# A change to a kernel

A Trainium2 kernel in Tile for eight cores. Each change is traced through the code before it is run; then its result is given, and at the end why.

## The inputs

From the reference program:

~~~python
kernel_name = 'mk_adj_resnorm_d2_adj_r2_ab6372'
~~~

The reference program's inputs, by name, type and shape, before any split over the cores:

~~~text
x: bfloat16 [16, 512, 256]
adj: bfloat16 [16, 512, 512]
nodemask: bfloat16 [16, 512]
L0_gnn_W1: bfloat16 [512, 256]
L0_gnn_b1: bfloat16 [512]
L0_gnn_gamma: bfloat16 [512]
L0_gnn_beta: bfloat16 [512]
L0_gnn_W2: bfloat16 [256, 512]
L0_gnn_b2: bfloat16 [256]
L1_gnn_Wqk: bfloat16 [256, 512]
L1_gnn_Wv: bfloat16 [256, 256]
~~~

## The kernel

This version passes the check below.

~~~python
from concourse import bass, mybir
from concourse.libnrt import PhysicalAddress, logical_to_physical_core_id, get_dma_mask_from_physical
from concourse.masks import make_identity
BF = mybir.dt.bfloat16
F32 = mybir.dt.float32
OP = mybir.AluOpType
ACT = mybir.ActivationFunctionType
AX = mybir.AxisListType
LN_EPS = 1e-5
NS = 2
def input_shard_spec():
    s8 = ("core_a", "core_b", "hbm")
    return {
        "x": (s8, None, None),
        "adj": (s8, None, None),
        "nodemask": (s8, None),
    }
def kernel(tc, ins, outs):
    nc = tc.nc
    x_d, adj_d, mask_d = ins["x"], ins["adj"], ins["nodemask"]
    W1_d, b1_d, gam_d, bet_d = ins["L0_gnn_W1"], ins["L0_gnn_b1"], ins["L0_gnn_gamma"], ins["L0_gnn_beta"]
    W2_d, b2_d = ins["L0_gnn_W2"], ins["L0_gnn_b2"]
    Wqk_d, Wv_d = ins["L1_gnn_Wqk"], ins["L1_gnn_Wv"]
    out_d = outs[0]
    with (
        tc.sbuf_pool(name="const", bufs=1) as cp,
        tc.sbuf_pool(name="work", bufs=2) as wp,
        tc.psum_pool(name="ps", bufs=6) as pp,
        tc.psum_pool(name="pst", bufs=2) as pt,
    ):
        nc.scalar.preload_act_table_set("natural_log_exp_and_others")
        adj_t, x_t, w_t, m_t, mB_t = [], [], [], [], []
        for n in range(NS):
            a = cp.tile([128, 4, 512], BF, name=f"adj{n}")
            adj_t.append(a)
            x_t.append(cp.tile([128, 4, 256], BF, name=f"x{n}"))
            w_t.append(cp.tile([128, 4], BF, name=f"w{n}"))
            m_t.append(cp.tile([128, 4], BF, name=f"m{n}"))
            mB_t.append(cp.tile([128, 512], BF, name=f"mB{n}"))
        W1n = cp.tile([128, 4, 256], BF, name="W1n")
        W2n = cp.tile([128, 2, 512], BF, name="W2n")
        Wqkn = cp.tile([128, 2, 512], BF, name="Wqkn")
        Wvn = cp.tile([128, 2, 256], BF, name="Wvn")
        b1c = cp.tile([128, 4], BF, name="b1c")
        gamB = cp.tile([128, 512], BF, name="gamB")
        betB = cp.tile([128, 512], BF, name="betB")
        b2B = cp.tile([128, 256], BF, name="b2B")
        def rows(ap):
            return ap.rearrange("(p t) d -> p t d", t=4)
        def load_adj(n):
            src = rows(adj_d[n])
            for t in range(4):
                eng = nc.sync if t % 2 == 0 else nc.scalar
                eng.dma_start(out=adj_t[n][:, t, :], in_=src[:, t, :])
        load_adj(0)
        nc.gpsimd.dma_start(out=w_t[0][:], in_=adj_d[0, 0, :].rearrange("(p k) -> p k", k=4))
        nc.sync.dma_start(out=x_t[0][:], in_=rows(x_d[0]))
        nc.scalar.dma_start(out=W1n[:], in_=rows(W1_d[:, :]))
        nc.sync.dma_start(out=W2n[:], in_=W2_d[:, :].rearrange("(o p) h -> p o h", p=128))
        nc.gpsimd.dma_start(out=b1c[:], in_=b1_d[:].rearrange("(p t) -> p t", t=4))
        nc.sync.dma_start(out=gamB[:], in_=gam_d[:].partition_broadcast(128))
        nc.sync.dma_start(out=betB[:], in_=bet_d[:].partition_broadcast(128))
        nc.sync.dma_start(out=b2B[:], in_=b2_d[:].partition_broadcast(128))
        nc.sync.dma_start(out=Wqkn[:], in_=Wqk_d[:, :].rearrange("(o p) a -> p o a", p=128))
        nc.sync.dma_start(out=Wvn[:], in_=Wv_d[:, :].rearrange("(o p) a -> p o a", p=128))
        for n in range(NS):
            nc.gpsimd.dma_start(out=m_t[n][:], in_=mask_d[n].rearrange("(p t) -> p t", t=4))
            nc.gpsimd.dma_start(out=mB_t[n][:], in_=mask_d[n].partition_broadcast(128))
        load_adj(1)
        nc.sync.dma_start(out=x_t[1][:], in_=rows(x_d[1]))
        nc.gpsimd.dma_start(out=w_t[1][:], in_=adj_d[1, 0, :].rearrange("(p k) -> p k", k=4))
        identf = cp.tile([128, 128], F32, name="identf")
        make_identity(nc, identf[:])
        ident = cp.tile([128, 128], BF, name="ident")
        nc.vector.tensor_copy(ident[:], identf[:])
        onesb = cp.tile([128, 128], BF, name="onesb")
        nc.vector.memset(onesb[:], 1.0)
        onesf = cp.tile([128, 128], F32, name="onesf")
        nc.vector.memset(onesf[:], 1.0)
        epsc = cp.tile([128, 1], F32, name="epsc")
        nc.vector.memset(epsc[:], LN_EPS)
        W1T = cp.tile([128, 2, 512], BF, name="W1T")
        W2cT = cp.tile([128, 4, 256], BF, name="W2cT")
        Mm = cp.tile([128, 2, 256], BF, name="Mm")
        tB = cp.tile([128, 256], F32, name="tB")
        b1f = cp.tile([128, 4], F32, name="b1f")
        def transposes(dst_ps, pairs):
            for col, src in pairs:
                nc.tensor.transpose(dst_ps[:, col:col + 128], src, ident[:])
        def prep_w1():
            nc.vector.tensor_copy(b1f[:], b1c[:])
            ps = pt.tile([128, 1024], BF, name="tr")
            transposes(ps, [(kd * 512 + t * 128, W1n[:, t, kd * 128:(kd + 1) * 128]) for kd in range(2) for t in range(4)])
            nc.scalar.copy(W1T[:].rearrange("p a b -> p (a b)"), ps[:])
        def prep_w2():
            W2g = cp.tile([128, 2, 512], F32, name="W2g")
            W2c = cp.tile([128, 2, 512], BF, name="W2c")
            junk = cp.tile([128, 512], BF, name="junk")
            sm = cp.tile([128, 8], F32, name="w2sm")
            for o in range(2):
                nc.vector.scalar_tensor_tensor(W2g[:, o, :], W2n[:, o, :], 1.0, gamB[:], OP.mult, OP.mult, accum_out=sm[:, o:o + 1])
                nc.vector.scalar_tensor_tensor(junk[:], W2n[:, o, :], 1.0, betB[:], OP.mult, OP.mult, accum_out=sm[:, 2 + o:3 + o])
            nc.vector.tensor_scalar_mul(sm[:, 4:6], sm[:, 0:2], 1.0 / 512)
            for o in range(2):
                nc.vector.tensor_scalar(W2c[:, o, :], W2g[:, o, :], sm[:, 4 + o:5 + o], None, OP.subtract)
            ps = pt.tile([128, 1024], BF, name="tr")
            W2cv = W2c[:].rearrange("p o (q t) -> p o t q", t=4)
            transposes(ps, [(t * 256 + o * 128, W2cv[:, o, t, :]) for t in range(4) for o in range(2)])
            nc.scalar.copy(W2cT[:].rearrange("p a b -> p (a b)"), ps[:])
            dg = cp.tile([128, 2, 128], F32, name="tdg")
            tps = pp.tile([128, 512], F32, name="mm")
            for o in range(2):
                nc.vector.tensor_scalar_mul(dg[:, o, :], identf[:], sm[:, 2 + o:3 + o])
                nc.tensor.matmul(tps[:, o * 128:(o + 1) * 128], lhsT=onesf[:], rhs=dg[:, o, :], start=True, stop=True)
            nc.vector.tensor_copy(tB[:], tps[:, 0:256])
        def prep_m():
            WT = cp.tile([128, 4, 256], BF, name="WT")
            ps = pt.tile([128, 1024], BF, name="tr")
            transposes(ps, [(ab * 256 + o * 128, Wqkn[:, o, ab * 128:(ab + 1) * 128]) for ab in range(4) for o in range(2)])
            nc.scalar.copy(WT[:].rearrange("p a b -> p (a b)"), ps[:])
            mp = pp.tile([128, 512], F32, name="mm")
            for o in range(2):
                for a in range(2):
                    nc.tensor.matmul(mp[:, o * 256:(o + 1) * 256], lhsT=WT[:, a, o * 128:(o + 1) * 128], rhs=WT[:, 2 + a, :], start=(a == 0), stop=(a == 1))
            nc.scalar.copy(Mm[:].rearrange("p a b -> p (a b)"), mp[:])
        def rstd_of(dst, var):
            nc.scalar.activation(dst, var, ACT.Ln, bias=epsc[:])
            nc.scalar.activation(dst, dst, ACT.Exp, scale=-0.5)
        outb = []
        def sample(n):
            adj, x, w, m, mB = adj_t[n], x_t[n], w_t[n], m_t[n], mB_t[n]
            H = wp.tile([128, 4, 512], BF, name="H")
            for t in range(4):
                nc.vector.tensor_scalar(H[:, t, :], adj[:, t, :], 0.0, None, OP.not_equal)
            adjm = wp.tile([128, 4, 512], BF, name="adjm")
            for t in range(4):
                nc.gpsimd.tensor_tensor(adjm[:, t, :], adj[:, t, :], mB[:], OP.mult)
            x2b = wp.tile([128, 4, 256], BF, name="x2b")
            HT = wp.tile([128, 4, 512], BF, name="HT")
            HTB = wp.tile([128, 4, 512], BF, name="HTB")
            Be = wp.tile([128, 4], F32, name="Be")
            Hv = H[:].rearrange("p t (q k) -> p t k q", k=4)
            for kk in range(2):
                ps = pt.tile([128, 1024], BF, name="tr")
                transposes(ps, [(k2 * 512 + t * 128, Hv[:, t, kk * 2 + k2, :]) for k2 in range(2) for t in range(4)])
                for k2 in range(2):
                    k = kk * 2 + k2
                    nc.scalar.activation(HT[:, k, :], ps[:, k2 * 512:(k2 + 1) * 512], ACT.Copy, accum_out=Be[:, k:k + 1])
            Ber = wp.tile([128, 4], F32, name="Ber")
            nc.vector.tensor_scalar_max(Ber[:], Be[:], 1.0)
            nc.vector.reciprocal(Ber[:], Ber[:])
            for k in range(4):
                nc.vector.tensor_scalar_mul(HTB[:, k, :], HT[:, k, :], Ber[:, k:k + 1])
            dps = pp.tile([128, 512], F32, name="mm")
            for t in range(4):
                for k in range(4):
                    nc.tensor.matmul(dps[:, t:t + 1], lhsT=HT[:, k, t * 128:(t + 1) * 128], rhs=w[:, k:k + 1], start=(k == 0), stop=(k == 3))
            D = wp.tile([128, 4], F32, name="D")
            Dm = wp.tile([128, 4], F32, name="Dm")
            nc.vector.tensor_scalar(Dm[:], dps[:, 0:4], 0.0, None, OP.is_gt)
            nc.vector.tensor_scalar_max(D[:], dps[:, 0:4], 1e-30)
            nc.vector.reciprocal(D[:], D[:])
            nc.vector.tensor_tensor(D[:], D[:], Dm[:], OP.mult)
            Dg = wp.tile([128, 4, 128], BF, name="Dg")
            for t in range(4):
                nc.vector.tensor_scalar_mul(Dg[:, t, :], ident[:], D[:, t:t + 1])
            dbp = pp.tile([128, 512], F32, name="mm")
            for t in range(4):
                nc.tensor.matmul(dbp[:, t * 128:(t + 1) * 128], lhsT=onesb[:], rhs=Dg[:, t, :], start=True, stop=True)
            DB = wp.tile([128, 512], F32, name="DB")
            nc.scalar.copy(DB[:], dbp[:])
            A = wp.tile([128, 4, 512], BF, name="A")
            for i in range(4):
                aps = pp.tile([128, 512], F32, name="mm")
                for k in range(4):
                    nc.tensor.matmul(aps[:, 0:512 - 128 * i], lhsT=HTB[:, k, i * 128:(i + 1) * 128], rhs=HT[:, k, i * 128:512], start=(k == 0), stop=(k == 3))
                if i % 2 == 0:
                    nc.vector.tensor_copy(A[:, i, i * 128:512], aps[:, 0:512 - 128 * i])
                else:
                    nc.scalar.copy(A[:, i, i * 128:512], aps[:, 0:512 - 128 * i])
            for i in range(1, 4):
                ps = pt.tile([128, 1024], BF, name="tr")
                transposes(ps, [(j * 128, A[:, j, i * 128:(i + 1) * 128]) for j in range(i)])
                nc.vector.tensor_copy(A[:, i, 0:i * 128], ps[:, 0:i * 128])
            zT = wp.tile([128, 2, 512], BF, name="zT")
            for o in range(2):
                zps = pp.tile([128, 512], F32, name="mm")
                for c in range(4):
                    nc.tensor.matmul(zps[:], lhsT=x[:, c, o * 128:(o + 1) * 128], rhs=A[:, c, :], start=(c == 0), stop=(c == 3))
                nc.vector.tensor_tensor(zT[:, o, :], zps[:], DB[:], OP.mult)
            hT = wp.tile([128, 4, 512], BF, name="hT")
            hq = wp.tile([128, 4, 512], BF, name="hq")
            for t in range(4):
                hps = pp.tile([128, 512], F32, name="mm")
                for o in range(2):
                    nc.tensor.matmul(hps[:], lhsT=W1T[:, o, t * 128:(t + 1) * 128], rhs=zT[:, o, :], start=(o == 0), stop=(o == 1))
                nc.scalar.activation(hT[:, t, :], hps[:], ACT.Relu, bias=b1f[:, t:t + 1])
                nc.gpsimd.tensor_tensor(hq[:, t, :], hT[:, t, :], hT[:, t, :], OP.mult)
            for t in range(4):
                nc.vector.scalar_tensor_tensor(x2b[:, t, :], x[:, t, :], 2.0, b2B[:], OP.mult, OP.add)
            sps = pp.tile([128, 512], F32, name="mm")
            for ct in range(4):
                for t in range(4):
                    nc.tensor.matmul(sps[:, ct:ct + 1], lhsT=hT[:, t, ct * 128:(ct + 1) * 128], rhs=onesb[:, 0:1], start=(t == 0), stop=(t == 3))
                for t in range(4):
                    nc.tensor.matmul(sps[:, 4 + ct:5 + ct], lhsT=hq[:, t, ct * 128:(ct + 1) * 128], rhs=onesb[:, 0:1], start=(t == 0), stop=(t == 3))
            st = wp.tile([128, 8], F32, name="st")
            nc.vector.tensor_scalar_mul(st[:], sps[:, 0:8], 1.0 / 512)
            var = wp.tile([128, 4], F32, name="var")
            nc.vector.tensor_tensor(var[:], st[:, 0:4], st[:, 0:4], OP.mult)
            nc.vector.tensor_tensor(var[:], st[:, 4:8], var[:], OP.subtract)
            nc.vector.tensor_scalar_max(var[:], var[:], 0.0)
            rs = wp.tile([128, 4], F32, name="rs")
            rstd_of(rs[:], var[:])
            xw = wp.tile([128, 4, 256], BF, name="xw")
            for ct in range(4):
                wps = pp.tile([128, 512], F32, name="mm")
                for t in range(4):
                    nc.tensor.matmul(wps[:, 0:256], lhsT=hT[:, t, ct * 128:(ct + 1) * 128], rhs=W2cT[:, t, :], start=(t == 0), stop=(t == 3))
                nc.vector.scalar_tensor_tensor(xw[:, ct, :], wps[:, 0:256], rs[:, ct:ct + 1], tB[:], OP.mult, OP.add)
            r = wp.tile([128, 4, 256], F32, name="r")
            bst = wp.tile([128, 4, 6], F32, name="bst")
            mv = wp.tile([128, 4, 2], F32, name="mv")
            for ct in range(4):
                yps = pp.tile([128, 512], F32, name="mm")
                for c in range(4):
                    nc.tensor.matmul(yps[:, 0:256], lhsT=A[:, c, ct * 128:(ct + 1) * 128], rhs=xw[:, c, :], start=(c == 0), stop=(c == 3))
                nc.vector.scalar_tensor_tensor(r[:, ct, :], yps[:, 0:256], D[:, ct:ct + 1], x2b[:, ct, :], OP.mult, OP.add)
                nc.vector.bn_stats(bst[:, ct, :], r[:, ct, :])
                nc.vector.bn_aggr(mv[:, ct, :], bst[:, ct, :])
            rs1 = wp.tile([128, 4], F32, name="rs1")
            rstd_of(rs1[:], mv[:, :, 1])
            x1 = wp.tile([128, 4, 256], BF, name="x1")
            for ct in range(4):
                nc.vector.tensor_scalar(x1[:, ct, :], r[:, ct, :], mv[:, ct, 0:1], rs1[:, ct:ct + 1], OP.subtract, OP.mult)
            x1T = wp.tile([128, 2, 512], BF, name="x1T")
            ps = pt.tile([128, 1024], BF, name="tr")
            transposes(ps, [(o * 512 + t * 128, x1[:, t, o * 128:(o + 1) * 128]) for t in range(4) for o in range(2)])
            nc.scalar.copy(x1T[:, 0, :], ps[:, 0:512])
            nc.vector.tensor_copy(x1T[:, 1, :], ps[:, 512:1024])
            y2T = wp.tile([128, 2, 512], BF, name="y2T")
            for o in range(2):
                yps = pp.tile([128, 512], F32, name="mm")
                for q in range(2):
                    nc.tensor.matmul(yps[:], lhsT=Mm[:, q, o * 128:(o + 1) * 128], rhs=x1T[:, q, :], start=(q == 0), stop=(q == 1))
                nc.scalar.copy(y2T[:, o, :], yps[:])
            wv = wp.tile([128, 4], F32, name="wv")
            junk2 = wp.tile([128, 512], BF, name="junk2")
            for t in range(4):
                sp = pp.tile([128, 512], F32, name="mm")
                for o in range(2):
                    nc.tensor.matmul(sp[:], lhsT=y2T[:, o, t * 128:(t + 1) * 128], rhs=x1T[:, o, :], start=(o == 0), stop=(o == 1))
                nc.vector.scalar_tensor_tensor(
                    junk2[:].rearrange("p (a b) -> p a b", a=4), sp[:].rearrange("p (a b) -> p a b", a=4), 1.0 / 16.0,
                    adjm[:, t, :].rearrange("p (q k) -> p k q", k=4), OP.mult, OP.mult, accum_out=wv[:, t:t + 1])
            nc.vector.tensor_tensor(wv[:], wv[:], m[:], OP.mult)
            v = []
            for h in range(2):
                vp = pp.tile([128, 512], F32, name="mm")
                for t2 in range(2):
                    t = h * 2 + t2
                    for o in range(2):
                        nc.tensor.matmul(vp[:, t2 * 256:(t2 + 1) * 256], lhsT=x1T[:, o, t * 128:(t + 1) * 128], rhs=Wvn[:, o, :], start=(o == 0), stop=(o == 1))
                v.append(vp)
            sm = wp.tile([128, 16], F32, name="sm")
            nc.vector.reduce_max(sm[:, 0:1], wv[:], AX.X)
            mps = pt.tile([128, 512], F32, name="tr")
            nc.tensor.transpose(mps[0:1, 0:128], sm[:, 0:1], identf[:])
            nc.vector.reduce_max(sm[0:1, 1:2], mps[0:1, 0:128], AX.X)
            mps2 = pt.tile([128, 512], F32, name="tr")
            nc.tensor.matmul(mps2[:, 0:1], lhsT=onesf[0:1, :], rhs=sm[0:1, 1:2], start=True, stop=True)
            nc.vector.tensor_scalar_mul(sm[:, 2:3], mps2[:, 0:1], -1.0)
            e = wp.tile([128, 4], F32, name="e")
            nc.scalar.activation(e[:], wv[:], ACT.Exp, bias=sm[:, 2:3], accum_out=sm[:, 3:4])
            mps3 = pt.tile([128, 512], F32, name="tr")
            nc.tensor.matmul(mps3[:, 0:1], lhsT=onesf[:], rhs=sm[:, 3:4], start=True, stop=True)
            nc.vector.reciprocal(sm[:, 4:5], mps3[:, 0:1])
            nc.vector.tensor_scalar_mul(e[:], e[:], sm[:, 4:5])
            r2 = wp.tile([128, 4, 256], F32, name="r2")
            bst2 = wp.tile([128, 4, 6], F32, name="bst2")
            mv2 = wp.tile([128, 4, 2], F32, name="mv2")
            for t in range(4):
                nc.vector.scalar_tensor_tensor(r2[:, t, :], v[t // 2][:, (t % 2) * 256:(t % 2 + 1) * 256], e[:, t:t + 1], x1[:, t, :], OP.mult, OP.add)
                nc.vector.bn_stats(bst2[:, t, :], r2[:, t, :])
                nc.vector.bn_aggr(mv2[:, t, :], bst2[:, t, :])
            rs2 = wp.tile([128, 4], F32, name="rs2")
            rstd_of(rs2[:], mv2[:, :, 1])
            ob = cp.tile([128, 4, 256], BF, name=f"ob{n}")
            for t in range(4):
                nc.vector.tensor_scalar(ob[:, t, :], r2[:, t, :], mv2[:, t, 0:1], rs2[:, t:t + 1], OP.subtract, OP.mult)
            outb.append(ob)
        recv = [cp.tile([128, 8, 1024], BF, name=f"recv{n}") for n in range(NS)]
        def arms(fn):
            for arm in tc.SwitchCoreId([mybir.EngineType.Pool, mybir.EngineType.SP]):
                rank = arm.logical % 8
                base = arm.logical - rank
                node = arm.node_id_4
                ph = [logical_to_physical_core_id(base + q, node, trn_type="TRN2") for q in range(8)]
                fn(arm, rank, ph, node)
        prep_w1()
        prep_w2()
        prep_m()
        sample(0)
        sample(1)
        with tc.collective(replica_groups=[list(range(8))], shared_outs=[r[:] for r in recv], sems=NS) as cc:
            for n in range(NS):
                def body(arm, rank, ph, node, n=n):
                    if rank == 0:
                        tot = sum(bin(get_dma_mask_from_physical(ph[q], ph[0])).count("1") for q in range(1, 8))
                        if n == 0:
                            cc.wait_entry_barrier(synchronizes=[recv[0][:], recv[1][:]])
                        ov = out_d[:, :, :].rearrange("(r s) (p t) d -> s p r (t d)", s=2, t=4)[n]
                        nc.sync.dma_start(out=ov[:, 0, :], in_=outb[n][:].rearrange("p t d -> p (t d)"))
                        cc.wait_inc(cc.sems[n], tot, acquire=[recv[n][:]])
                        nc.sync.dma_start(out=ov[:, 1:8, :], in_=recv[n][:, 1:8, :])
                    else:
                        pa = PhysicalAddress.from_phys(ph[0], node_id=node)
                        cc.remote_dma(recv[n][:, rank, :], outb[n][:].rearrange("p t d -> p (t d)"), remote_sem=cc.sems[n],
                                      pid=pa.pnc, routing_id=pa.rid, dma_engine_mask=get_dma_mask_from_physical(arm.pa.phys, ph[0]))
                arms(body)
~~~

## The check

Each version is built for the chip and then run in the instruction-level simulator with its race detector on. The run must end, and the outputs must be finite and agree with the reference within bounds. A version can fail by a data race, a semaphore race, a deadlock, NaN or inf, wrong values, a read of memory that it has not written, or a refusal by the build. The simulator fills memory that was never written with NaN and refuses most reads of bytes that still belong to an earlier tile. Tile gives a tile its slot at its first write; tiles of one tag take their slots in the order in which the code first writes them, while other ready work may be reordered; a deadlock over slots is found when the kernel is built.

## Change 1, to the kernel above

~~~diff
--- before.py
+++ after.py
@@ -24,15 +24,26 @@
     out_d = outs[0]
     with (
         tc.sbuf_pool(name="const", bufs=1) as cp,
-        tc.sbuf_pool(name="work", bufs=2) as wp,
+        tc.sbuf_pool(name="work", bufs=1) as wp,
         tc.psum_pool(name="ps", bufs=6) as pp,
-        tc.psum_pool(name="pst", bufs=2) as pt,
+        tc.psum_pool(name="psv", bufs=2) as pv,
     ):
         nc.scalar.preload_act_table_set("natural_log_exp_and_others")
+        warm = cp.tile([128, 512], BF, name="warm")
+        nc.vector.memset(warm[:], 0.0)
+        ident = cp.tile([128, 128], BF, name="ident")
+        make_identity(nc, ident[:])
+        identf = cp.tile([128, 128], F32, name="identf")
+        make_identity(nc, identf[:])
+        onesb = cp.tile([128, 128], BF, name="onesb")
+        nc.vector.memset(onesb[:], 1.0)
+        onesf = cp.tile([128, 128], F32, name="onesf")
+        nc.vector.memset(onesf[:], 1.0)
+        epsc = cp.tile([128, 1], F32, name="epsc")
+        nc.vector.memset(epsc[:], LN_EPS)
         adj_t, x_t, w_t, m_t, mB_t = [], [], [], [], []
         for n in range(NS):
-            a = cp.tile([128, 4, 512], BF, name=f"adj{n}")
-            adj_t.append(a)
+            adj_t.append(cp.tile([128, 4, 512], BF, name=f"adj{n}"))
             x_t.append(cp.tile([128, 4, 256], BF, name=f"x{n}"))
             w_t.append(cp.tile([128, 4], BF, name=f"w{n}"))
             m_t.append(cp.tile([128, 4], BF, name=f"m{n}"))
@@ -49,76 +60,71 @@
             return ap.rearrange("(p t) d -> p t d", t=4)
         def load_adj(n):
             src = rows(adj_d[n])
-            for t in range(4):
-                eng = nc.sync if t % 2 == 0 else nc.scalar
-                eng.dma_start(out=adj_t[n][:, t, :], in_=src[:, t, :])
+            nc.sync.dma_start(out=adj_t[n][:, 0:2, :], in_=src[:, 0:2, :])
+            nc.scalar.dma_start(out=adj_t[n][:, 2:4, :], in_=src[:, 2:4, :])
         load_adj(0)
+        load_adj(1)
         nc.gpsimd.dma_start(out=w_t[0][:], in_=adj_d[0, 0, :].rearrange("(p k) -> p k", k=4))
+        nc.gpsimd.dma_start(out=w_t[1][:], in_=adj_d[1, 0, :].rearrange("(p k) -> p k", k=4))
+        nc.gpsimd.dma_start(out=b1c[:], in_=b1_d[:].rearrange("(p t) -> p t", t=4))
+        nc.sync.dma_start(out=W1n[:], in_=rows(W1_d[:, :]))
         nc.sync.dma_start(out=x_t[0][:], in_=rows(x_d[0]))
-        nc.scalar.dma_start(out=W1n[:], in_=rows(W1_d[:, :]))
+        nc.sync.dma_start(out=x_t[1][:], in_=rows(x_d[1]))
         nc.sync.dma_start(out=W2n[:], in_=W2_d[:, :].rearrange("(o p) h -> p o h", p=128))
-        nc.gpsimd.dma_start(out=b1c[:], in_=b1_d[:].rearrange("(p t) -> p t", t=4))
         nc.sync.dma_start(out=gamB[:], in_=gam_d[:].partition_broadcast(128))
         nc.sync.dma_start(out=betB[:], in_=bet_d[:].partition_broadcast(128))
         nc.sync.dma_start(out=b2B[:], in_=b2_d[:].partition_broadcast(128))
         nc.sync.dma_start(out=Wqkn[:], in_=Wqk_d[:, :].rearrange("(o p) a -> p o a", p=128))
         nc.sync.dma_start(out=Wvn[:], in_=Wv_d[:, :].rearrange("(o p) a -> p o a", p=128))
         for n in range(NS):
-            nc.gpsimd.dma_start(out=m_t[n][:], in_=mask_d[n].rearrange("(p t) -> p t", t=4))
-            nc.gpsimd.dma_start(out=mB_t[n][:], in_=mask_d[n].partition_broadcast(128))
-        load_adj(1)
-        nc.sync.dma_start(out=x_t[1][:], in_=rows(x_d[1]))
-        nc.gpsimd.dma_start(out=w_t[1][:], in_=adj_d[1, 0, :].rearrange("(p k) -> p k", k=4))
-        identf = cp.tile([128, 128], F32, name="identf")
-        make_identity(nc, identf[:])
-        ident = cp.tile([128, 128], BF, name="ident")
-        nc.vector.tensor_copy(ident[:], identf[:])
-        onesb = cp.tile([128, 128], BF, name="onesb")
-        nc.vector.memset(onesb[:], 1.0)
-        onesf = cp.tile([128, 128], F32, name="onesf")
-        nc.vector.memset(onesf[:], 1.0)
-        epsc = cp.tile([128, 1], F32, name="epsc")
-        nc.vector.memset(epsc[:], LN_EPS)
+            nc.sync.dma_start(out=mB_t[n][:], in_=mask_d[n].partition_broadcast(128))
+            nc.sync.dma_start(out=m_t[n][:], in_=mask_d[n].rearrange("(p t) -> p t", t=4))
         W1T = cp.tile([128, 2, 512], BF, name="W1T")
         W2cT = cp.tile([128, 4, 256], BF, name="W2cT")
         Mm = cp.tile([128, 2, 256], BF, name="Mm")
         tB = cp.tile([128, 256], F32, name="tB")
         b1f = cp.tile([128, 4], F32, name="b1f")
+        def pst():
+            return pp.tile([128, 1024], BF, name="tr", tag="mm")
+        def psf():
+            return pp.tile([128, 512], F32, name="mm", tag="mm")
         def transposes(dst_ps, pairs):
             for col, src in pairs:
                 nc.tensor.transpose(dst_ps[:, col:col + 128], src, ident[:])
         def prep_w1():
+            ps = pst()
+            transposes(ps, [(kd * 512 + t * 128, W1n[:, t, kd * 128:(kd + 1) * 128]) for kd in range(2) for t in range(4)])
+            nc.vector.tensor_copy(W1T[:].rearrange("p a b -> p (a b)"), ps[:])
             nc.vector.tensor_copy(b1f[:], b1c[:])
-            ps = pt.tile([128, 1024], BF, name="tr")
-            transposes(ps, [(kd * 512 + t * 128, W1n[:, t, kd * 128:(kd + 1) * 128]) for kd in range(2) for t in range(4)])
-            nc.scalar.copy(W1T[:].rearrange("p a b -> p (a b)"), ps[:])
-        def prep_w2():
-            W2g = cp.tile([128, 2, 512], F32, name="W2g")
-            W2c = cp.tile([128, 2, 512], BF, name="W2c")
-            junk = cp.tile([128, 512], BF, name="junk")
-            sm = cp.tile([128, 8], F32, name="w2sm")
-            for o in range(2):
-                nc.vector.scalar_tensor_tensor(W2g[:, o, :], W2n[:, o, :], 1.0, gamB[:], OP.mult, OP.mult, accum_out=sm[:, o:o + 1])
-                nc.vector.scalar_tensor_tensor(junk[:], W2n[:, o, :], 1.0, betB[:], OP.mult, OP.mult, accum_out=sm[:, 2 + o:3 + o])
-            nc.vector.tensor_scalar_mul(sm[:, 4:6], sm[:, 0:2], 1.0 / 512)
-            for o in range(2):
-                nc.vector.tensor_scalar(W2c[:, o, :], W2g[:, o, :], sm[:, 4 + o:5 + o], None, OP.subtract)
-            ps = pt.tile([128, 1024], BF, name="tr")
+        W2g = cp.tile([128, 2, 512], F32, name="W2g")
+        W2c = cp.tile([128, 2, 512], BF, name="W2c")
+        junk = cp.tile([128, 512], BF, name="junk")
+        w2s = cp.tile([128, 8], F32, name="w2sm")
+        def prep_w2a():
+            for o in range(2):
+                nc.vector.scalar_tensor_tensor(W2g[:, o, :], W2n[:, o, :], 1.0, gamB[:], OP.mult, OP.mult, accum_out=w2s[:, o:o + 1])
+                nc.vector.scalar_tensor_tensor(junk[:], W2n[:, o, :], 1.0, betB[:], OP.mult, OP.mult, accum_out=w2s[:, 2 + o:3 + o])
+            nc.vector.tensor_scalar_mul(w2s[:, 4:6], w2s[:, 0:2], 1.0 / 512)
+            for o in range(2):
+                nc.vector.tensor_scalar(W2c[:, o, :], W2g[:, o, :], w2s[:, 4 + o:5 + o], None, OP.subtract)
+        def prep_w2b():
+            ps = pst()
             W2cv = W2c[:].rearrange("p o (q t) -> p o t q", t=4)
             transposes(ps, [(t * 256 + o * 128, W2cv[:, o, t, :]) for t in range(4) for o in range(2)])
             nc.scalar.copy(W2cT[:].rearrange("p a b -> p (a b)"), ps[:])
             dg = cp.tile([128, 2, 128], F32, name="tdg")
-            tps = pp.tile([128, 512], F32, name="mm")
-            for o in range(2):
-                nc.vector.tensor_scalar_mul(dg[:, o, :], identf[:], sm[:, 2 + o:3 + o])
+            tps = psf()
+            for o in range(2):
+                nc.gpsimd.tensor_scalar(dg[:, o, :], identf[:], w2s[:, 2 + o:3 + o], 1.0, OP.mult, OP.mult)
                 nc.tensor.matmul(tps[:, o * 128:(o + 1) * 128], lhsT=onesf[:], rhs=dg[:, o, :], start=True, stop=True)
-            nc.vector.tensor_copy(tB[:], tps[:, 0:256])
-        def prep_m():
-            WT = cp.tile([128, 4, 256], BF, name="WT")
-            ps = pt.tile([128, 1024], BF, name="tr")
+            nc.scalar.copy(tB[:], tps[:, 0:256])
+        WT = cp.tile([128, 4, 256], BF, name="WT")
+        def prep_ma():
+            ps = pst()
             transposes(ps, [(ab * 256 + o * 128, Wqkn[:, o, ab * 128:(ab + 1) * 128]) for ab in range(4) for o in range(2)])
             nc.scalar.copy(WT[:].rearrange("p a b -> p (a b)"), ps[:])
-            mp = pp.tile([128, 512], F32, name="mm")
+        def prep_mb():
+            mp = psf()
             for o in range(2):
                 for a in range(2):
                     nc.tensor.matmul(mp[:, o * 256:(o + 1) * 256], lhsT=WT[:, a, o * 128:(o + 1) * 128], rhs=WT[:, 2 + a, :], start=(a == 0), stop=(a == 1))
@@ -127,127 +133,150 @@
             nc.scalar.activation(dst, var, ACT.Ln, bias=epsc[:])
             nc.scalar.activation(dst, dst, ACT.Exp, scale=-0.5)
         outb = []
+        for n in range(NS):
+            outb.append(cp.tile([128, 4, 256], BF, name=f"ob{n}"))
+        def norm_tile(dst, src, mv, rs, nb, t):
+            if t % 2 == 0:
+                nc.vector.tensor_scalar(dst, src, mv[:, t, 0:1], rs[:, t:t + 1], OP.subtract, OP.mult)
+            else:
+                nc.scalar.activation(dst, src, ACT.Identity, scale=rs[:, t:t + 1], bias=nb[:, t:t + 1])
         def sample(n):
             adj, x, w, m, mB = adj_t[n], x_t[n], w_t[n], m_t[n], mB_t[n]
-            H = wp.tile([128, 4, 512], BF, name="H")
-            for t in range(4):
-                nc.vector.tensor_scalar(H[:, t, :], adj[:, t, :], 0.0, None, OP.not_equal)
-            adjm = wp.tile([128, 4, 512], BF, name="adjm")
-            for t in range(4):
-                nc.gpsimd.tensor_tensor(adjm[:, t, :], adj[:, t, :], mB[:], OP.mult)
-            x2b = wp.tile([128, 4, 256], BF, name="x2b")
-            HT = wp.tile([128, 4, 512], BF, name="HT")
-            HTB = wp.tile([128, 4, 512], BF, name="HTB")
-            Be = wp.tile([128, 4], F32, name="Be")
+            def T(shape, dt, name):
+                return wp.tile(shape, dt, name=f"{name}_{n}")
+            H = T([128, 4, 512], BF, "H")
+            for t in (0, 2):
+                nc.vector.tensor_scalar(H[:, t:t + 2, :], adj[:, t:t + 2, :], 0.0, None, OP.not_equal)
+            HT = T([128, 4, 512], BF, "HT")
+            HTB = T([128, 4, 512], BF, "HTB")
+            Be = T([128, 4], F32, "Be")
+            Ber = T([128, 4], F32, "Ber")
             Hv = H[:].rearrange("p t (q k) -> p t k q", k=4)
             for kk in range(2):
-                ps = pt.tile([128, 1024], BF, name="tr")
+                ps = pst()
                 transposes(ps, [(k2 * 512 + t * 128, Hv[:, t, kk * 2 + k2, :]) for k2 in range(2) for t in range(4)])
-                for k2 in range(2):
-                    k = kk * 2 + k2
-                    nc.scalar.activation(HT[:, k, :], ps[:, k2 * 512:(k2 + 1) * 512], ACT.Copy, accum_out=Be[:, k:k + 1])
-            Ber = wp.tile([128, 4], F32, name="Ber")
+                k = kk * 2
+                nc.scalar.activation(HT[:, k, :], ps[:, 0:512], ACT.Copy, accum_out=Be[:, k:k + 1])
+                nc.vector.tensor_scalar(HT[:, k + 1, :], ps[:, 512:1024], 1.0, 0.0, OP.mult, OP.add, accum_out=Be[:, k + 1:k + 2])
             nc.vector.tensor_scalar_max(Ber[:], Be[:], 1.0)
             nc.vector.reciprocal(Ber[:], Ber[:])
             for k in range(4):
                 nc.vector.tensor_scalar_mul(HTB[:, k, :], HT[:, k, :], Ber[:, k:k + 1])
-            dps = pp.tile([128, 512], F32, name="mm")
+            yield
+            dps = psf()
             for t in range(4):
                 for k in range(4):
                     nc.tensor.matmul(dps[:, t:t + 1], lhsT=HT[:, k, t * 128:(t + 1) * 128], rhs=w[:, k:k + 1], start=(k == 0), stop=(k == 3))
-            D = wp.tile([128, 4], F32, name="D")
-            Dm = wp.tile([128, 4], F32, name="Dm")
+            D = T([128, 4], F32, "D")
+            Dm = T([128, 4], F32, "Dm")
             nc.vector.tensor_scalar(Dm[:], dps[:, 0:4], 0.0, None, OP.is_gt)
             nc.vector.tensor_scalar_max(D[:], dps[:, 0:4], 1e-30)
             nc.vector.reciprocal(D[:], D[:])
             nc.vector.tensor_tensor(D[:], D[:], Dm[:], OP.mult)
-            Dg = wp.tile([128, 4, 128], BF, name="Dg")
-            for t in range(4):
-                nc.vector.tensor_scalar_mul(Dg[:, t, :], ident[:], D[:, t:t + 1])
-            dbp = pp.tile([128, 512], F32, name="mm")
-            for t in range(4):
-                nc.tensor.matmul(dbp[:, t * 128:(t + 1) * 128], lhsT=onesb[:], rhs=Dg[:, t, :], start=True, stop=True)
-            DB = wp.tile([128, 512], F32, name="DB")
-            nc.scalar.copy(DB[:], dbp[:])
-            A = wp.tile([128, 4, 512], BF, name="A")
+            Dg = T([128, 4, 128], BF, "Dg")
+            for t in range(4):
+                nc.gpsimd.tensor_scalar(Dg[:, t, :], ident[:], D[:, t:t + 1], 1.0, OP.mult, OP.mult)
+            A = T([128, 4, 512], BF, "A")
             for i in range(4):
-                aps = pp.tile([128, 512], F32, name="mm")
+                aps = psf()
                 for k in range(4):
                     nc.tensor.matmul(aps[:, 0:512 - 128 * i], lhsT=HTB[:, k, i * 128:(i + 1) * 128], rhs=HT[:, k, i * 128:512], start=(k == 0), stop=(k == 3))
-                if i % 2 == 0:
-                    nc.vector.tensor_copy(A[:, i, i * 128:512], aps[:, 0:512 - 128 * i])
-                else:
-                    nc.scalar.copy(A[:, i, i * 128:512], aps[:, 0:512 - 128 * i])
+                nc.scalar.copy(A[:, i, i * 128:512], aps[:, 0:512 - 128 * i])
+            yield
+            dbp = psf()
+            for t in range(4):
+                nc.tensor.matmul(dbp[:, t * 128:(t + 1) * 128], lhsT=onesb[:], rhs=Dg[:, t, :], start=True, stop=True)
+            ps = pst()
+            off = [0, 0, 128, 384]
             for i in range(1, 4):
-                ps = pt.tile([128, 1024], BF, name="tr")
-                transposes(ps, [(j * 128, A[:, j, i * 128:(i + 1) * 128]) for j in range(i)])
-                nc.vector.tensor_copy(A[:, i, 0:i * 128], ps[:, 0:i * 128])
-            zT = wp.tile([128, 2, 512], BF, name="zT")
-            for o in range(2):
-                zps = pp.tile([128, 512], F32, name="mm")
+                transposes(ps, [(off[i] + j * 128, A[:, j, i * 128:(i + 1) * 128]) for j in range(i)])
+                nc.vector.tensor_copy(A[:, i, 0:i * 128], ps[:, off[i]:off[i] + i * 128])
+            DB = T([128, 512], F32, "DB")
+            nc.scalar.copy(DB[:], dbp[:])
+            adjm = T([128, 4, 512], BF, "adjm")
+            yield
+            zT = T([128, 2, 512], BF, "zT")
+            for o in range(2):
+                zps = psf()
                 for c in range(4):
                     nc.tensor.matmul(zps[:], lhsT=x[:, c, o * 128:(o + 1) * 128], rhs=A[:, c, :], start=(c == 0), stop=(c == 3))
                 nc.vector.tensor_tensor(zT[:, o, :], zps[:], DB[:], OP.mult)
-            hT = wp.tile([128, 4, 512], BF, name="hT")
-            hq = wp.tile([128, 4, 512], BF, name="hq")
-            for t in range(4):
-                hps = pp.tile([128, 512], F32, name="mm")
+            x2b = T([128, 4, 256], BF, "x2b")
+            nc.gpsimd.tensor_tensor(x2b[:], x[:], x[:], OP.add)
+            nc.gpsimd.tensor_tensor(x2b[:], x2b[:], b2B[:].unsqueeze(1).to_broadcast([128, 4, 256]), OP.add)
+            for t in range(4):
+                nc.gpsimd.tensor_tensor(adjm[:, t, :], adj[:, t, :], mB[:], OP.mult)
+            yield
+            hT = T([128, 4, 512], BF, "hT")
+            hq = T([128, 4, 512], BF, "hq")
+            for t in range(4):
+                hps = psf()
                 for o in range(2):
                     nc.tensor.matmul(hps[:], lhsT=W1T[:, o, t * 128:(t + 1) * 128], rhs=zT[:, o, :], start=(o == 0), stop=(o == 1))
                 nc.scalar.activation(hT[:, t, :], hps[:], ACT.Relu, bias=b1f[:, t:t + 1])
-                nc.gpsimd.tensor_tensor(hq[:, t, :], hT[:, t, :], hT[:, t, :], OP.mult)
-            for t in range(4):
-                nc.vector.scalar_tensor_tensor(x2b[:, t, :], x[:, t, :], 2.0, b2B[:], OP.mult, OP.add)
-            sps = pp.tile([128, 512], F32, name="mm")
+                nc.vector.tensor_tensor(hq[:, t, :], hT[:, t, :], hT[:, t, :], OP.mult)
+            yield
+            wps = []
             for ct in range(4):
+                wps.append(psf())
                 for t in range(4):
-                    nc.tensor.matmul(sps[:, ct:ct + 1], lhsT=hT[:, t, ct * 128:(ct + 1) * 128], rhs=onesb[:, 0:1], start=(t == 0), stop=(t == 3))
-                for t in range(4):
-                    nc.tensor.matmul(sps[:, 4 + ct:5 + ct], lhsT=hq[:, t, ct * 128:(ct + 1) * 128], rhs=onesb[:, 0:1], start=(t == 0), stop=(t == 3))
-            st = wp.tile([128, 8], F32, name="st")
+                    nc.tensor.matmul(wps[ct][:, 0:256], lhsT=hT[:, t, ct * 128:(ct + 1) * 128], rhs=W2cT[:, t, :], start=(t == 0), stop=(t == 3))
+                if ct == 1:
+                    sps = psf()
+                    for c2 in range(4):
+                        for t in range(4):
+                            nc.tensor.matmul(sps[:, c2:c2 + 1], lhsT=hT[:, t, c2 * 128:(c2 + 1) * 128], rhs=onesb[:, 0:1], start=(t == 0), stop=(t == 3))
+                        for t in range(4):
+                            nc.tensor.matmul(sps[:, 4 + c2:5 + c2], lhsT=hq[:, t, c2 * 128:(c2 + 1) * 128], rhs=onesb[:, 0:1], start=(t == 0), stop=(t == 3))
+            st = T([128, 8], F32, "st")
             nc.vector.tensor_scalar_mul(st[:], sps[:, 0:8], 1.0 / 512)
-            var = wp.tile([128, 4], F32, name="var")
+            var = T([128, 4], F32, "var")
             nc.vector.tensor_tensor(var[:], st[:, 0:4], st[:, 0:4], OP.mult)
             nc.vector.tensor_tensor(var[:], st[:, 4:8], var[:], OP.subtract)
             nc.vector.tensor_scalar_max(var[:], var[:], 0.0)
-            rs = wp.tile([128, 4], F32, name="rs")
+            rs = T([128, 4], F32, "rs")
             rstd_of(rs[:], var[:])
-            xw = wp.tile([128, 4, 256], BF, name="xw")
+            xw = T([128, 4, 256], BF, "xw")
             for ct in range(4):
-                wps = pp.tile([128, 512], F32, name="mm")
-                for t in range(4):
-                    nc.tensor.matmul(wps[:, 0:256], lhsT=hT[:, t, ct * 128:(ct + 1) * 128], rhs=W2cT[:, t, :], start=(t == 0), stop=(t == 3))
-                nc.vector.scalar_tensor_tensor(xw[:, ct, :], wps[:, 0:256], rs[:, ct:ct + 1], tB[:], OP.mult, OP.add)
-            r = wp.tile([128, 4, 256], F32, name="r")
-            bst = wp.tile([128, 4, 6], F32, name="bst")
-            mv = wp.tile([128, 4, 2], F32, name="mv")
+                nc.vector.scalar_tensor_tensor(xw[:, ct, :], wps[ct][:, 0:256], rs[:, ct:ct + 1], tB[:], OP.mult, OP.add)
+            yield
+            r = T([128, 4, 256], F32, "r")
+            bst = T([128, 4, 6], F32, "bst")
+            mv = T([128, 4, 2], F32, "mv")
+            rs1 = T([128, 4], F32, "rs1")
+            nb1 = T([128, 4], F32, "nb1")
+            x1 = T([128, 4, 256], BF, "x1")
             for ct in range(4):
-                yps = pp.tile([128, 512], F32, name="mm")
+                yps = psf()
                 for c in range(4):
                     nc.tensor.matmul(yps[:, 0:256], lhsT=A[:, c, ct * 128:(ct + 1) * 128], rhs=xw[:, c, :], start=(c == 0), stop=(c == 3))
                 nc.vector.scalar_tensor_tensor(r[:, ct, :], yps[:, 0:256], D[:, ct:ct + 1], x2b[:, ct, :], OP.mult, OP.add)
                 nc.vector.bn_stats(bst[:, ct, :], r[:, ct, :])
                 nc.vector.bn_aggr(mv[:, ct, :], bst[:, ct, :])
-            rs1 = wp.tile([128, 4], F32, name="rs1")
-            rstd_of(rs1[:], mv[:, :, 1])
-            x1 = wp.tile([128, 4, 256], BF, name="x1")
-            for ct in range(4):
-                nc.vector.tensor_scalar(x1[:, ct, :], r[:, ct, :], mv[:, ct, 0:1], rs1[:, ct:ct + 1], OP.subtract, OP.mult)
-            x1T = wp.tile([128, 2, 512], BF, name="x1T")
-            ps = pt.tile([128, 1024], BF, name="tr")
+                if ct % 2 == 1:
+                    sl = slice(ct - 1, ct + 1)
+                    rstd_of(rs1[:, sl], mv[:, sl, 1])
+                    nc.vector.scalar_tensor_tensor(nb1[:, sl], mv[:, sl, 0], -1.0, rs1[:, sl], OP.mult, OP.mult)
+                    for t in (ct - 1, ct):
+                        norm_tile(x1[:, t, :], r[:, t, :], mv, rs1, nb1, t)
+            yield
+            x1T = T([128, 2, 512], BF, "x1T")
+            ps = pst()
             transposes(ps, [(o * 512 + t * 128, x1[:, t, o * 128:(o + 1) * 128]) for t in range(4) for o in range(2)])
             nc.scalar.copy(x1T[:, 0, :], ps[:, 0:512])
             nc.vector.tensor_copy(x1T[:, 1, :], ps[:, 512:1024])
-            y2T = wp.tile([128, 2, 512], BF, name="y2T")
-            for o in range(2):
-                yps = pp.tile([128, 512], F32, name="mm")
+            yield
+            y2T = T([128, 2, 512], BF, "y2T")
+            for o in range(2):
+                yps = psf()
                 for q in range(2):
                     nc.tensor.matmul(yps[:], lhsT=Mm[:, q, o * 128:(o + 1) * 128], rhs=x1T[:, q, :], start=(q == 0), stop=(q == 1))
                 nc.scalar.copy(y2T[:, o, :], yps[:])
-            wv = wp.tile([128, 4], F32, name="wv")
-            junk2 = wp.tile([128, 512], BF, name="junk2")
-            for t in range(4):
-                sp = pp.tile([128, 512], F32, name="mm")
+            yield
+            wv = T([128, 4], F32, "wv")
+            junk2 = T([128, 512], BF, "junk2")
+            for t in range(4):
+                sp = psf()
                 for o in range(2):
                     nc.tensor.matmul(sp[:], lhsT=y2T[:, o, t * 128:(t + 1) * 128], rhs=x1T[:, o, :], start=(o == 0), stop=(o == 1))
                 nc.vector.scalar_tensor_tensor(
@@ -256,39 +285,43 @@
             nc.vector.tensor_tensor(wv[:], wv[:], m[:], OP.mult)
             v = []
             for h in range(2):
-                vp = pp.tile([128, 512], F32, name="mm")
+                vp = pv.tile([128, 512], F32, name="v", tag="v")
                 for t2 in range(2):
                     t = h * 2 + t2
                     for o in range(2):
                         nc.tensor.matmul(vp[:, t2 * 256:(t2 + 1) * 256], lhsT=x1T[:, o, t * 128:(t + 1) * 128], rhs=Wvn[:, o, :], start=(o == 0), stop=(o == 1))
                 v.append(vp)
-            sm = wp.tile([128, 16], F32, name="sm")
+            yield
+            sm = T([128, 16], F32, "sm")
             nc.vector.reduce_max(sm[:, 0:1], wv[:], AX.X)
-            mps = pt.tile([128, 512], F32, name="tr")
+            mps = psf()
             nc.tensor.transpose(mps[0:1, 0:128], sm[:, 0:1], identf[:])
             nc.vector.reduce_max(sm[0:1, 1:2], mps[0:1, 0:128], AX.X)
-            mps2 = pt.tile([128, 512], F32, name="tr")
+            mps2 = psf()
             nc.tensor.matmul(mps2[:, 0:1], lhsT=onesf[0:1, :], rhs=sm[0:1, 1:2], start=True, stop=True)
             nc.vector.tensor_scalar_mul(sm[:, 2:3], mps2[:, 0:1], -1.0)
-            e = wp.tile([128, 4], F32, name="e")
+            e = T([128, 4], F32, "e")
             nc.scalar.activation(e[:], wv[:], ACT.Exp, bias=sm[:, 2:3], accum_out=sm[:, 3:4])
-            mps3 = pt.tile([128, 512], F32, name="tr")
+            mps3 = psf()
             nc.tensor.matmul(mps3[:, 0:1], lhsT=onesf[:], rhs=sm[:, 3:4], start=True, stop=True)
             nc.vector.reciprocal(sm[:, 4:5], mps3[:, 0:1])
             nc.vector.tensor_scalar_mul(e[:], e[:], sm[:, 4:5])
-            r2 = wp.tile([128, 4, 256], F32, name="r2")
-            bst2 = wp.tile([128, 4, 6], F32, name="bst2")
-            mv2 = wp.tile([128, 4, 2], F32, name="mv2")
+            r2 = T([128, 4, 256], F32, "r2")
+            bst2 = T([128, 4, 6], F32, "bst2")
+            mv2 = T([128, 4, 2], F32, "mv2")
+            rs2 = T([128, 4], F32, "rs2")
+            nb2 = T([128, 4], F32, "nb2")
             for t in range(4):
                 nc.vector.scalar_tensor_tensor(r2[:, t, :], v[t // 2][:, (t % 2) * 256:(t % 2 + 1) * 256], e[:, t:t + 1], x1[:, t, :], OP.mult, OP.add)
                 nc.vector.bn_stats(bst2[:, t, :], r2[:, t, :])
                 nc.vector.bn_aggr(mv2[:, t, :], bst2[:, t, :])
-            rs2 = wp.tile([128, 4], F32, name="rs2")
-            rstd_of(rs2[:], mv2[:, :, 1])
-            ob = cp.tile([128, 4, 256], BF, name=f"ob{n}")
-            for t in range(4):
-                nc.vector.tensor_scalar(ob[:, t, :], r2[:, t, :], mv2[:, t, 0:1], rs2[:, t:t + 1], OP.subtract, OP.mult)
-            outb.append(ob)
+                if t % 2 == 1:
+                    sl = slice(t - 1, t + 1)
+                    rstd_of(rs2[:, sl], mv2[:, sl, 1])
+                    nc.vector.scalar_tensor_tensor(nb2[:, sl], mv2[:, sl, 0], -1.0, rs2[:, sl], OP.mult, OP.mult)
+                    for q in (t - 1, t):
+                        norm_tile(outb[n][:, q, :], r2[:, q, :], mv2, rs2, nb2, q)
+            yield
         recv = [cp.tile([128, 8, 1024], BF, name=f"recv{n}") for n in range(NS)]
         def arms(fn):
             for arm in tc.SwitchCoreId([mybir.EngineType.Pool, mybir.EngineType.SP]):
@@ -297,11 +330,18 @@
                 node = arm.node_id_4
                 ph = [logical_to_physical_core_id(base + q, node, trn_type="TRN2") for q in range(8)]
                 fn(arm, rank, ph, node)
-        prep_w1()
-        prep_w2()
-        prep_m()
-        sample(0)
-        sample(1)
+        E = mybir.EngineType
+        wps_ = psf()
+        for i in range(9):
+            nc.tensor.matmul(wps_[:], lhsT=warm[:, 0:128], rhs=warm[:], start=True, stop=True)
+        prep = {(1, 0): [prep_w1], (0, 2): [prep_w2a], (1, 2): [prep_w2b], (1, 3): [prep_ma], (1, 4): [prep_mb]}
+        with tc.manual_schedule(engines={E.PE, E.Activation, E.DVE, E.Pool}):
+            gens = [sample(0), sample(1)]
+            for step in range(12):
+                for n in range(NS):
+                    next(gens[n], None)
+                    for f in prep.get((n, step), []):
+                        f()
         with tc.collective(replica_groups=[list(range(8))], shared_outs=[r[:] for r in recv], sems=NS) as cc:
             for n in range(NS):
                 def body(arm, rank, ph, node, n=n):
~~~

### Trace

1. Hunks in order.
 - Pools: `work` goes to `bufs=1`; `pst` is dropped; a new PSUM pool `psv` (`pv`) has `bufs=2`; `ps` keeps `bufs=6`. Constants move to the top, with a new `warm`.
 - Loads: `load_adj` becomes two DMAs per sample; masks and `W1n` change queue.
 - Prep: split into `prep_w1`, `prep_w2a`, `prep_w2b`, `prep_ma`, `prep_mb`. Helpers `pst()` and `psf()` share tag `mm`.
 - `sample` becomes a generator with tiles named `{name}_{n}`; some work moves to Pool; `norm_tile`, `nb1` and `nb2` are new; `x1` and output are normalised in pairs.
 - `v` moves to tag `v` in `pv`, and a `yield` follows it.
 - Driver: nine warm-up matmuls, then `tc.manual_schedule(engines={E.PE, E.Activation, E.DVE, E.Pool})` around an interleave of two generators.

2. PSUM banks. `pst()` is 1024 bf16 = 2048 B and `psf()` is 512 fp32 = 2048 B, one bank each. Six `mm` banks plus two `v` banks make eight, the whole of PSUM. It fits.

3. SBUF. Formerly two buffers per work tag; now one buffer for each of two names. The main work tiles total about 52 KiB per sample, 104 KiB for both. Constants with the two 16 KiB `recv` tiles come to about 77 KiB. The sum near 181 KiB is well under the 208 KiB that the Trainium skill gives as usable. `warm` adds 1 KiB. No space fault.

4. Step numbers. Counting the `yield` lines: step 0 builds `HT`/`HTB`; 1 `D` and `A`; 2 `DB` and the mirrored `A`; 3 `zT`, `x2b`, `adjm`; 4 `hT`/`hq`; 5 `wps`, `sps`, `xw`; 6 `r`, `x1`; 7 `x1T`; 8 `y2T`; 9 `wv` and `v`; 10 softmax, `r2` and output. `next(gens[n], None)` at step 11 ends harmlessly, so twelve trips cover all code.

5. Are prep results written before use? `prep_w1` at (1,0) writes `W1T`, read at step 4. `prep_w2a` at (0,2) precedes `prep_w2b` at (1,2), and `W2cT` is read at step 5. `prep_ma` at (1,3) precedes `prep_mb` at (1,4), and `Mm` is read at step 8. All come earlier in the code.

6. Tag `mm` at its fullest, step 5: `wps[0]`, `wps[1]`, `sps`, `wps[2]`, `wps[3]` are five live tiles of six slots. Their readers, `tensor_scalar_mul(st...)` and the four `xw` instructions, stand before the same step's `yield`. Sample 1 then asks for five; it waits on DVE work of sample 0 that needs no later PE work. Step 2 holds `dbp` and `ps` together, both read within the step. Warm-up tile `wps_` has no reader and frees after its matmuls. No cycle in `mm`.

7. Step 2's one `ps` for three groups: columns 0:128, 128:384, 384:768, via `off = [0, 0, 128, 384]`. Total 768 of 1024, disjoint. Transposes and DVE copies alternate in one bank; tile dependencies serialise same-bank pairs, and a transpose overwrites rather than accumulates, so earlier bits do no harm.

8. New operands. Pool instructions read `ident`, `D`, `identf`, `w2s`, `x`, `x2b`, `b2B`, `adj`, `mB`, all SBUF, respecting the Trainium skill's rule that GpSimd has no PSUM access. The DVE copy `tensor_scalar(HT..., 1.0, 0.0, OP.mult, OP.add, accum_out=Be...)` has one PSUM input and an fp32 accumulator. `norm_tile` on ScalarE computes r·rs + (−mean·rs), equal to (r−mean)·rs. `x + x` then `+ b2B` equals the old `x2b`. No value fault.

9. Tag `v`. Question: who frees its two slots before the other sample needs them? Lines: `vp = pv.tile([128, 512], F32, name="v", tag="v")` for `h in range(2)`, so each sample takes two. Writers are at step 9; the only readers are at step 10: `scalar_tensor_tensor(r2[:, t, :], v[t // 2]...)`. Trips by hand:
 - step 9, n=0: PE matmuls write v0 (slot 0) and v1 (slot 1).
 - step 9, n=1: PE matmuls want v2 and v3. Both slots are held; v2 needs v0's readers, `r2` t=0 and 1 of sample 0.
 - step 10, n=0: those readers are issued only here, after sample 1's `v` matmuls in code order.

10. Can sample 0's step 10 advance while sample 1's `v` matmul waits? `r2` needs `e[:, t:t + 1]`. `e` needs `sm[:, 4:5]`, the reciprocal of `mps3`, a PE matmul. Before it, `sm[:, 2:3]` needs `mps2`, another PE matmul, and that needs `nc.tensor.transpose(mps[0:1, 0:128], sm[:, 0:1], identf[:])`, also PE. All three follow sample 1's `v` matmuls in the code. The Trainium skill states that TensorE matmuls start and complete in program order, with only weight loads pulled ahead, so the hardware cannot pass the blocked matmul.

11. Could the scheduler put sample 0's transpose first? Without a fixed order it could, since `mps` is in tag `mm`, whose slots are free, and the order of same-tag first writes does not tie it to the tiles of tag `v`. But the emission is inside `tc.manual_schedule` with `E.PE` listed. Its body is not printed; its name and engine set indicate that those engines keep the written order. Then the cycle is: PE v2 matmul (sample 1) → slot 0 release → DVE `r2` (sample 0) → `e` → PE `mps3`/`mps2`/`mps` (sample 0) → behind the v2 matmul on PE. Nothing printed breaks it: `pv` has two slots, and four tiles would have to be live.

12. Remaining places. Cross-core code is unchanged: rank 0 sends its own rows by DMA, the others write `recv`, and `tot` is as before. `outb` tiles are now allocated early but first written at step 10, before `body` reads them.

13. Weighing. Space, operands, preparation order and values all close. The `v` tag carries a circular wait set by the interleave and two slots, independent of timing once PE order is kept. The forecast is a slot deadlock, met when the schedule is built. The remaining doubt is whether `manual_schedule` lets PE work be reordered.

Verdict before the run: it deadlocks (chance of passing: 7 in 100).

### Result

The version deadlocked.

~~~text
concourse.bass_interp.DeadlockException: Deadlock detected!
Tile v_856 (needed by I-857, InstMatmult from kernel.py::292) is waiting for a slot of tag 'v' (without tag= or offset=, a tile's tag is its name) of pool 'psv' (bufs=2); all of that tag's slots are held by v_827, v_832.
If the tiles on a line above must be live at the same time, raise bufs= for their tag or give some of them another tag.
Core 0, ins I-858, InstMatmult from kernel.py::292 deadlocked waiting for instruction I-857, InstMatmult from kernel.py::292 to start in instruction I-858
Core 0, ins I-859, InstMatmult from kernel.py::292 deadlocked waiting for instruction I-858, InstMatmult from kernel.py::292 to start in instruction I-859
Core 0, ins I-864, InstMatmult from kernel.py::292 deadlocked waiting for instruction I-857, InstMatmult from kernels/tile_own_a
~~~

## Trying a fix

Steps 9 to 11 found it: `v_827` and `v_832` are sample 0's two `v` tiles, `v_856` is sample 1's first, and I-857 is its matmul. The repair moves the `yield` ahead of `v = []`, so each sample's `v` writers and readers share one step.

~~~diff
--- before.py
+++ after.py
@@ -284,4 +284,5 @@
                     adjm[:, t, :].rearrange("p (q k) -> p k q", k=4), OP.mult, OP.mult, accum_out=wv[:, t:t + 1])
             nc.vector.tensor_tensor(wv[:], wv[:], m[:], OP.mult)
+            yield
             v = []
             for h in range(2):
@@ -292,5 +293,4 @@
                         nc.tensor.matmul(vp[:, t2 * 256:(t2 + 1) * 256], lhsT=x1T[:, o, t * 128:(t + 1) * 128], rhs=Wvn[:, o, :], start=(o == 0), stop=(o == 1))
                 v.append(vp)
-            yield
             sm = T([128, 16], F32, "sm")
             nc.vector.reduce_max(sm[:, 0:1], wv[:], AX.X)
~~~

Sample 1's `v` matmuls now follow sample 0's whole step 10, so the `r2` readers that free slots depend only on earlier PE work, and two `v` tiles suffice. The step count stays eleven, within twelve trips. Tag `mm` gains no live tile, and SBUF is unchanged. The remaining risk is a value or race fault later in the run that the deadlock hid, in `norm_tile`, the paired statistics or the Pool work; none shows in the code. Chance of passing: 88 in 100.

The patched version passed the check.

The check passed, which confirms that a `yield` before `v = []` lets the two `v` slots serve both samples; the patched version was not run on a chip. This cures the fault. It gives up placing sample 1's `v` matmuls before sample 0's softmax in TensorE order. Writing the `v` loop after `mps3`, still in the readers' step, would be another place to mend.

## Why change 1 failed

A slot is reused only after the last reader of its tile, so no reader may depend on work queued behind the next writer on an engine whose order is kept. The message gives the two held slots; the kept order is inferred from `tc.manual_schedule` with `E.PE`. Before the change, `sample(0)` was written whole before `sample(1)`, and `v` used the six-slot `mm` tag. A deadlock over slots is found when the kernel is built, so nothing reaches a chip.

The trace in hindsight. Steps 9 to 11 decided it and hold. Step 11 inferred the kept order from the name and engine set of `tc.manual_schedule`, whose body is not printed; the deadlock supports that reading, since a free order could have let sample 0's softmax go ahead. The patched version moved only the `yield` and passed, so the check found no second fault in the parts that steps 2 to 8 and 12 cleared.

To carry over. When samples are interleaved under a fixed engine order, count for each pool tag the tiles of all samples that are already written and whose last read or write is still to come at every `yield`, and add the most tiles that the step written next holds at once. Here that is two of sample 0 and two of sample 1, against two slots. If the total exceeds `bufs`, check whether the readers that free the slots depend on work queued behind the first write that finds no free slot.
